# A change to a kernel

A Trainium2 kernel in raw Bass. Each change is traced through the code before it is run; then its result is given, and at the end why.

## The inputs

From the reference program:

~~~python
kernel_name = 'mk_conv_attn_hybrid_d2_conv_nchw512_r4_289ad9'
~~~

The reference program's inputs, by name, type and shape:

~~~text
x: float32 [16, 128, 16, 16]
L0_conv_Wq: float32 [16, 128]
L0_conv_bq: float32 [16]
L0_conv_Wk: float32 [16, 128]
L0_conv_bk: float32 [16]
L0_conv_Wv: float32 [128, 128]
L0_conv_bv: float32 [128]
L0_conv_gamma: float32 [1]
L1_attn_Wq: float32 [128, 128]
L1_attn_Wk: float32 [128, 128]
L1_attn_Wv: float32 [128, 128]
L1_attn_Wo: float32 [128, 128]
L1_ffn_router_w: float32 [128, 8]
L1_ffn_router_b: float32 [8]
L1_ffn_w1: float32 [8, 128, 256]
L1_ffn_b1: float32 [8, 256]
L1_ffn_wg: float32 [8, 256, 256]
L1_ffn_bg: float32 [8, 256]
L1_ffn_wv: float32 [8, 256, 256]
L1_ffn_bv: float32 [8, 256]
L1_ffn_w2: float32 [8, 256, 128]
L1_ffn_b2: float32 [8, 128]
~~~

## The kernel

This version passes the check below. Parts that the changes do not touch are left out, as marked.

~~~python
from contextlib import ExitStack
import concourse.bass as bass
import numpy as np
from concourse import mybir
F32 = mybir.dt.float32
F32R = mybir.dt.float32r
BF16 = mybir.dt.bfloat16
U32 = mybir.dt.uint32
I32 = mybir.dt.int32
ALU = mybir.AluOpType
ACT = mybir.ActivationFunctionType
AX = mybir.AxisListType
B = 16
C = 128
N = 256
P = 128
TPB = N // P
NT = B * TPB
TOK = B * N
KD = 16
H = 8
HD = 16
E = 8
TOP = 2
FF = 256
GN_EPS = 1e-5
LN_EPS = 1e-5
SCALE = 0.25
RING = 3
ROW_RING = 4
STACK = 6 * HD
QROWS = STACK + 3
LOADS = 6
PART = 32
ROW = C + 2
PAIR = 2 * P
SLOTS = TOK + PAIR
MAXT = TOK // PAIR
ST = 39
assert ST >= (TOP * TOK + E * (PAIR - 1)) // PAIR
LANES = 12
WORDS = -(-ST // 8)
ROUTE = 22
GN = ((0, 1), (1, 4), (4, 8), (8, B))
RAMP = 4
LAST_GROUP = RAMP + 1
EXPERT_AT = {2: 4, 3: 5, 4: 7, 5: 9, 6: 12, 7: 16}
SPARE = ST - TOP * TOK // PAIR
PADS = E + SPARE
FIRST_COLS = (("gavg", P), ("ident", P), ("wkv", C + KD), ("wq", KD), ("bkv", C + KD), ("bq", 1), ("gamma", 1))
LATER_COLS = (("lower", P), ("awq", C), ("awk", C), ("awv", C), ("awo", 2 * C), ("rw", E), ("rb", E),
              ("target", 2 * NT), ("prefer", E), ("first_slot", E), ("step", MAXT), ("upto", E * E),
              ("tile_no", ST), ("powers", 8))
N_FIRST = sum(n for _, n in FIRST_COLS)
N_COLS = N_FIRST + sum(n for _, n in LATER_COLS)
def need(eng, sem, items, per=1, cap=None):
    v = items * per
    if isinstance(v, int):
        if cap is not None:
            v = min(v, cap * per)
        if v <= 0:
            return
    eng.wait_ge(sem, v)
def done(eng, sem, images, per=1, extra=0):
    v = images * per + extra
    if isinstance(v, int):
        v = min(v, B * per)
        if v <= 0:
            return
    eng.wait_ge(sem, v)
def waits_after(eng, met, waits, most=None):
# ... lines 72 to 81 left out
    for w, v in zip(waits, values):
        if not isinstance(v, int) or v > 0:
            eng.wait_ge(w[0], v)
def done_after(eng, met, *waits):
    waits_after(eng, met, waits, B)
def need_after(eng, met, *waits):
    waits_after(eng, met, waits)
def part(t, a):
    return t[:, a:6 - a:5 - 2 * a, :]
def halves(t):
    return t[:].rearrange("p (a n) -> p a n", a=2)
def live(b):
    return not isinstance(b, int) or 0 <= b < B
def within(j):
    return not isinstance(j, int) or 0 <= j < ST
def pick(t, i, n=1):
    return t[:, bass.ds(i, n), :].rearrange("p a n -> p (a n)")
def front(b):
    return RAMP <= b < B
def steps(eng, step, last, first=RAMP - 1):
    for t in range(first, last):
        step(t, t % 2)
def expert_words(eng, packed):
    return [eng.value_load(packed[0:1, g:g + 1], min_val=0, max_val=E ** 8 - 1) for g in range(WORDS)]
def expert_of(eng, words, j):
    return eng.snap((words[j // 8] // E ** (j % 8)) % E)
# ... lines 108 to 123 left out
def hybrid_block(nc, x, cols, w1_t, b1, wg, bg, wv, bv2, w2, b2, pad, out):
    ctx = ExitStack()
    with ctx:
        def sb(name, shape, dt=F32):
            return ctx.enter_context(nc.sbuf_tensor(name, shape, dt))
        def ps(name, shape, dt=F32):
            return ctx.enter_context(nc.psum_tensor(name, shape, dt))
        def sem(name):
            return ctx.enter_context(nc.semaphore(name))
        X = sb("X", [P, B, N])
        T = sb("T", [P, NT, C])
        A = sb("A", [P, E, 2 * FF])
# ... lines 136 to 138 left out
        cs = sb("cs", [P, N_COLS])
        idb = sb("idb", [P, P], BF16)
        tri = sb("tri", [P, P], BF16)
        ones = sb("ones", [P, P], BF16)
# ... lines 143 to 159 left out
        ag1 = [sb(f"ag1{p}", [P, TPB, 2]) for p in range(2)]
        nm1 = [sb(f"nm1{p}", [P, TPB]) for p in range(2)]
        ve1 = [sb(f"ve1{p}", [P, TPB]) for p in range(2)]
        rs1 = [sb(f"rs1{p}", [P, TPB]) for p in range(2)]
        nb1 = [sb(f"nb1{p}", [P, TPB]) for p in range(2)]
        tn1 = [sb(f"tn1{p}", [P, TPB, C]) for p in range(2)]
        xnT = [sb(f"xnT{p}", [P, N]) for p in range(2)]
# ... lines 167 to 170 left out
        mrest = [sb(f"mrest{p}", [P, H * TPB]) for p in range(2)]
        mparts = [sb(f"mparts{p}", [P, 3, H * TPB], BF16) for p in range(2)]
        mrow = [sb(f"mrow{p}", [3 * H * TPB, P], BF16) for p in range(2)]
        oT = [sb(f"oT{p}", [P, 16, 32]) for p in range(2)]
        rden = [sb(f"rden{p}", [P, 16]) for p in range(2)]
# ... lines 176 to 224 left out
        MX = [ps(f"MX{i}", [P, 2, N]) for i in range(2)]
        EX = [ps(f"EX{i}", [P, 2, N]) for i in range(2)]
        PV = ps("PV", [P, 2, N])
        W = [ps(f"W{i}", [P, 512]) for i in range(3)]
        scr = nc.dram_tensor("qk_parts", (B, 6, P, N), BF16, kind="Internal").ap()
        slots = nc.dram_tensor("slots", (E * SLOTS + SPARE * PAIR, ROW), F32, kind="Internal").ap()
        res = nc.dram_tensor("res", (TOP * TOK + PADS * PAIR, C), F32, kind="Internal").ap()
# ... lines 232 to 248 left out
        def pair_of_rows(t, flat):
            return t[:].rearrange(flat)[:, 0:2 * ROW].rearrange("p (k c) -> p k c", c=ROW)
# ... lines 251 to 280 left out
        fin = [t[:].rearrange("p r n -> p (r n)").bitcast(F32)[:, 0:B // 2 * N].rearrange("p (b n) -> p b n", n=N)
               for t in (qst, kst)]
        names = """awo_ld one_ld x_ld0 x_ld1 x_ld2 x_ld3 warm_ok f_ld c_ld z_pool z_dve g_bn g_ag g_sq g_m2 g_mm g_all g_sqm g_var
            g_eps g_rstd g_shift idb_ok xn_ok xs_ok kv_mm kv_ok q_mm q_ok vk_mm vk_ok out_mm x1_ok
            t1_mm T_ok bn1 agg1 nm1_ok ve1_ok rs1_ok nb1_ok tn1_ok t2_mm xnT_ok qk_mm hi_ok rest_ok
            mid_ok lo_ok v_mm v_ok vaug_ok parts_st stack_ld mx_mm mx_ok mp0 mr0 mp1 mp2 mT_mm mT_ok
            mrow_ld ex_mm ex_ok pv_mm oT_ok rden_ok onrm_ok ao_ok wo_mm t2_ok bn2 agg2 nm2_ok ve2_ok
            rs2_ok nb2_ok tn2_ok t3_mm x2T_ok rt_mm lg_ok z_cum ones_ok w_ld fold_ld0 fold_ld1 fold_ld2 fold_ld3 fold_ld4 fold_ld5 fold_ld6 fold_ld7 bgv_ld bgvT_mm bgvT_ok
            fold_mm A_ok fbias_mm brow_ok browT_mm bias_ok route lexp_ok rank_mm copy_ok tag_ok gate_ok
            row_st0 row_st1 row_st2 row_st3 cend_ok cnt_mm cnt_ok tab tab_ok pad_st pad2_st slot_ld0 slot_ld1
            slot_ld2 slot_ld3 slot_ld4 slot_ld5 slot_ld6 slot_ld7 slot_ld8 slot_ld9 slot_ld10 slot_ld11 xT_mm xT_ok Ae_ok gate_mm val_mm sg_ok gT_ok
# ... lines 292 to 294 left out
        def pad_slots(eng, experts, pad_ok):
            eng.wait_ge(s["cnt_ok"], 1)
            for e in experts:
                n_e = eng.value_load(cnt_i[0:1, e:e + 1], min_val=0, max_val=TOK)
                eng.dma_start(slots[bass.ds(n_e + e * SLOTS, PAIR), :], pad[e]).then_inc(s[pad_ok], 16)
        def rows_sent(eng, b):
            if b >= 0:
                eng.wait_ge(s[f"row_st{b % ROW_RING}"], 16 * TOP * TPB * (b // ROW_RING + 1))
        block = ctx.enter_context(nc.Block())
        @block.sync
        def _(sp):
            def load_images(g):
                lo, hi = GN[g]
                sp.dma_start(X[:, lo:hi, :], x[lo:hi].rearrange("b c n -> c b n")).then_inc(s[f"x_ld{g}"], 16)
            def load_expert(e):
                if e >= 4:
                    sp.wait_ge(s["xn_ok"], 4 * (e - 3))
                    sp.wait_ge(s["xs_ok"], 4 * (e - 3))
                sp.dma_start(fold_1[e], w1_t[e].rearrange("(k f) d -> f k d", f=P)).then_inc(s[f"fold_ld{e}"], 16)
                for n, w in enumerate((wg, wv)):
                    sp.dma_start(fold_w[e][:, :, n * FF:(n + 1) * FF], w[e].rearrange("(k f) n -> f k n", f=P)
                                 ).then_inc(s[f"fold_ld{e}"], 16)
# ... lines 317 to 328 left out
            def step(t, p):
                b, q = t - 4, p
                if live(b):
                    ring = b % RING if isinstance(b, int) else sp.snap(b % RING)
                    done(sp, s["mT_ok"], b + 1)
                    for part in range(3):
                        d = qst[STACK + part:STACK + part + 1, bass.ds(ring, 1), :]
                        sp.dma_start(d.rearrange("p o (r t) -> p (o r) t", t=P),
                                     mrow[q][part * H * TPB:(part + 1) * H * TPB, :]
                                     ).then_inc(s["mrow_ld"], 16)
                b = t - 2
                if live(b):
                    ring = b % RING if isinstance(b, int) else sp.snap(b % RING)
                    done_after(sp, (s["x_ld0"], 16), (s["parts_st"], b + 1, 16),
                               (s["ex_mm"], b - RING + 1, H))
                    src = scr[bass.ds(b, 1)].rearrange("o a (d h) t -> (o a d) h t", h=H)
# ... lines 345 to 406 left out
                             fin[2 * g // (B // 2)][:, b:b + 2, :]).then_inc(s["out_st"], 16)
            sp.wait_ge(s["out_st"], 16 * B // 2)
        @block.gpsimd
        def _(pool):
            pool.memset(neg_half[:], -0.5).then_inc(s["z_pool"], 1)
            for p in range(2):
                pool.memset(vaug[p][:], 0.0).then_inc(s["z_pool"], 1)
            pool.wait_ge(s["z_pool"], 3)
            for p in range(2):
                pool.memset(vaug[p][:, :, :, HD:HD + 1], 1.0).then_inc(s["z_pool"], 1)
            def group_roots(lo, hi, again):
                pool.wait_ge(s["g_eps"], again + 1)
                pool.tensor_tensor(grstd[:, lo:hi], gvar[:, lo:hi], neg_half[:, lo:hi],
                                   ALU.pow).then_inc(s["g_rstd"], 1)
            group_roots(*GN[0], 0)
            pool.wait_ge(s["z_pool"], 5)
            pool.wait_ge(s["g_rstd"], 1)
            pool.memset(ones[:], 1.0).then_inc(s["ones_ok"], 1)
            met = (s["z_pool"], 5)
            def scatter_rows(b, q, n):
                done_after(pool, met, (s["route"], b + 1, ROUTE), (s["copy_ok"], b + 1),
                           (s["tag_ok"], b + 1), (s["gate_ok"], b + 1))
                for k in range(TPB):
                    pool.indirect_dma_start(
                        out=slots, out_offset=bass.IndirectOffsetOnAxis(ap=dest[q][:, n, k:k + 1], axis=0),
                        in_=rows[b % ROW_RING][:, n, k, :], in_offset=None
                        ).then_inc(s[f"row_st{b % ROW_RING}"], 16)
            def lo_parts(b, q):
                done(pool, s["mid_ok"], b + 1)
                done(pool, s["parts_st"], b - 1, 16)
                pool.tensor_tensor(part(parts[q], 2), halves(rest[q]), part(parts[q], 1),
                                   ALU.subtract).then_inc(s["lo_ok"], 1)
            def root_of_t(b):
                root(b, b % 2, nm1, ve1, rs1, nb1, "nm1_ok", "ve1_ok", "rs1_ok", "nb1_ok", "tn1_ok")
            def step(t, p):
                o = 1 - p
                b, q = t - 5, o
                if live(b):
                    done(pool, s["rden_ok"], b + 1)
                    done(pool, s["ao_ok"], b - 1)
                    pool.tensor_tensor(onrm[q][:].rearrange("p b (g d) -> p g b d", g=2),
                                       oT[q][:, :, 0:HD].rearrange("p (g b) d -> p g b d", g=2),
                                       rden[q][:].rearrange("p (g b o) -> p g b o", g=2, o=1).broadcast_to([P, 2, 8, HD]),
                                       ALU.mult).then_inc(s["onrm_ok"], 1)
                if live(t - 7):
                    scatter_rows(t - 7, o, 0)
                if live(t - 1):
                    lo_parts(t - 1, o)
                if live(t - 7):
                    scatter_rows(t - 7, o, 1)
                b, q = t - 3, o
                if live(b):
                    m = mneg[q][:].rearrange("p h k -> p (h k)")
                    done_after(pool, met, (s["mx_ok"], b + 1, H), (s["mT_mm"], b - 1))
                    pool.tensor_scalar(mparts[q][:, 0, :], m, 1.0, 0.0, ALU.mult, ALU.add).then_inc(s["mp0"], 1)
                    done(pool, s["mp0"], b + 1)
                    pool.tensor_tensor(mrest[q][:], m, mparts[q][:, 0, :], ALU.subtract).then_inc(s["mr0"], 1)
                    done_after(pool, met, (s["mr0"], b + 1))
                    pool.tensor_scalar(mparts[q][:, 1, :], mrest[q][:], 1.0, 0.0, ALU.mult,
                                       ALU.add).then_inc(s["mp1"], 1)
                    done(pool, s["mp1"], b + 1)
                    pool.tensor_tensor(mparts[q][:, 2, :], mrest[q][:], mparts[q][:, 1, :],
                                       ALU.subtract).then_inc(s["mp2"], 1)
                if t == LAST_GROUP:
                    group_roots(*GN[3], 3)
                b, q = t, p
                if front(b):
                    root(b, q, nm1, ve1, rs1, nb1, "nm1_ok", "ve1_ok", "rs1_ok", "nb1_ok", "tn1_ok")
                b, q = t - 5, o
                if live(b):
                    root(b, q, nm2, ve2, rs2, nb2, "nm2_ok", "ve2_ok", "rs2_ok", "nb2_ok", "tn2_ok")
            def root(b, q, nm, ve, rs, nb, nm_ok, ve_ok, rs_ok, nb_ok, used):
                done(pool, s[used], b - 1, TPB)
                done(pool, s[ve_ok], b + 1)
                pool.tensor_tensor(rs[q][:], ve[q][:], neg_half[:, 0:TPB], ALU.pow).then_inc(s[rs_ok], 1)
                done(pool, s[nm_ok], b + 1)
                done(pool, s[rs_ok], b + 1)
                pool.tensor_tensor(nb[q][:], nm[q][:], rs[q][:], ALU.mult).then_inc(s[nb_ok], 1)
            group_roots(*GN[1], 1)
            root_of_t(0)
            lo_parts(0, 0)
            root_of_t(1)
            group_roots(*GN[2], 2)
            root_of_t(2)
            lo_parts(1, 1)
            root_of_t(3)
            steps(pool, step, B + 7)
            for j in range(ST):
                for k in range(2):
                    pool.wait_ge(s["ys_ok"], 2 * j + k + 1)
                    pool.indirect_dma_start(
                        out=res, out_offset=bass.IndirectOffsetOnAxis(ap=target[j % LANES][:, k, :], axis=0),
                        in_=ys[j % 4][:, k, :], in_offset=None).then_inc(s[f"res_st{j % 4}"], 16)
        @block.scalar
        def _(act):
            act.dma_start(cs[:, 0:N_FIRST], cols[:, 0:N_FIRST]).then_inc(s["f_ld"], 16)
            act.wait_ge(s["z_pool"], 1)
            act.activation(warm[:], neg_half[:, 0:1], ACT.Exp).then_inc(s["warm_ok"], 1)
            def head_exp(b, h):
                done(act, s["ex_mm"], b, H, h + 1)
                done(act, s["pv_mm"], b - 1, 2, h // 4 + 1)
                act.activation(prob[:, h, :, :], EX[h % 2][:], ACT.Exp, scale=SCALE).then_inc(s["ex_ok"], 1)
            def norm_x(b, p):
                for g in range(len(GN)):
                    if b == GN[g][0]:
                        act.wait_ge(s["g_shift"], 2 * (g + 1))
                done(act, s["q_mm"], b - 1)
                act.activation(xn[p][:], pick(X, b), ACT.Identity, scale=grstd[:, bass.ds(b, 1)],
                               bias=gshift[:, bass.ds(b, 1)]).then_inc(s["xn_ok"], 1)
            def norm_plus_x(b, p):
                done(act, s["x1_ok"], b - 1)
                act.activation(xs[p][:], pick(X, b), ACT.Identity, scale=grstd1[:, bass.ds(b, 1)],
                               bias=gshift[:, bass.ds(b, 1)]).then_inc(s["xs_ok"], 1)
            def layer_norm(b, q, rs, nb, tn, nb_ok, tn_ok, used):
                done_after(act, (s["c_ld"], 16), (s[nb_ok], b + 1), (s[used], b - 1))
                for k in range(TPB):
                    act.activation(tn[:, k, :], pick(T, TPB * b + k), ACT.Identity, scale=rs[q][:, k:k + 1],
                                   bias=nb[q][:, k:k + 1]).then_inc(s[tn_ok], 1)
            def first_norm(b, q):
                layer_norm(b, q, rs1, nb1, tn1[q], "nb1_ok", "tn1_ok", "t2_mm")
            def normed_columns(b, q):
                done(act, s["t2_mm"], b + 1)
                done(act, s["v_mm"], b - 1)
                act.copy(xnT[q][:], W[0][:, 0:N]).then_inc(s["xnT_ok"], 1)
            def vk_columns(b, q):
                done(act, s["vk_mm"], b + 1)
                done(act, s["out_mm"], b - 1)
                act.activation(vkz[q][0:KD, :], W[1][0:KD, 0:C], ACT.Copy,
                               scale=gamma_c).then_inc(s["vk_ok"], 1)
            def query(b, q, bank):
                done(act, s["q_mm"], b + 1)
                act.activation(qz[q][0:KD, :], bank, ACT.Identity, bias=bq_c).then_inc(s["q_ok"], 1)
            def rows_of_t(b):
                done(act, s["t1_mm"], b + 1)
                act.copy(pick(T, TPB * b, TPB), W[2][:, 0:N]).then_inc(s["T_ok"], 1)
            def hi_parts(b, q):
                done(act, s["qk_mm"], b + 1)
                done(act, s["parts_st"], b - 1, 16)
                act.copy(part(parts[q], 0), halves(W[0])).then_inc(s["hi_ok"], 1)
            def mid_parts(b, q):
                done(act, s["rest_ok"], b + 1)
                act.copy(part(parts[q], 1), halves(rest[q])).then_inc(s["mid_ok"], 1)
            def values(b, bank):
                done(act, s["v_mm"], b + 1)
                done(act, s["vaug_ok"], b - RING + 1)
                act.copy(pick(vring, b % RING), bank).then_inc(s["v_ok"], 1)
            def folded(*experts):
                for e in experts:
                    act.wait_ge(s["fold_mm"], e + 1)
                    act.copy(pick(A, e), (EX[1] if e < 2 else MX[e % 2])[:].rearrange("p a n -> p (a n)")).then_inc(s["A_ok"], 1)
            def step(t, p):
                o = 1 - p
                e = live(t - 4)
                if live(t - 1):
                    first_norm(t - 1, o)
                if t == RAMP - 1:
                    folded(0)
                b, q = t - 6, p
                if live(b):
                    rows_sent(act, b - ROW_RING)
                    layer_norm(b, q, rs2, nb2, rows2[b % ROW_RING], "nb2_ok", "tn2_ok", "t3_mm")
                if live(t - 1):
                    normed_columns(t - 1, o)
                if front(t):
                    vk_columns(t, p)
                b, q = t - 6, p
                if live(b):
                    done(act, s["t3_mm"], b + 1)
                    done(act, s["rt_mm"], b - 1)
                    act.copy(x2T[q][:], W[2][:, 0:N]).then_inc(s["x2T_ok"], 1)
                if live(t - 1):
                    hi_parts(t - 1, o)
                if front(t):
                    query(t, p, W[2][0:KD, 0:N])
                if t < RAMP:
                    norm_x(t + 1, o)
                    norm_plus_x(t + 1, o)
                b, q = t - 6, p
                if live(b):
                    done(act, s["tn2_ok"], b + 1, TPB)
                    r = rows[b % ROW_RING]
                    act.copy(r[:, 1, :, 0:C], r[:, 0, :, 0:C]).then_inc(s["copy_ok"], 1)
                    act.copy(r[:, :, :, C + 1].bitcast(U32), tgt[:, :, bass.ds(TPB * b, TPB)]).then_inc(s["tag_ok"], 1)
                if live(t - 1):
                    mid_parts(t - 1, o)
                b, q = t - 4, p
                if live(b):
                    done(act, s["v_ok"], b + 1)
                    done(act, s["pv_mm"], b - 1, 2)
                    act.copy(vaug[q][:, :, :, 0:HD].rearrange("p k h d -> p (k h) d"),
                             pick(vring, b % RING).rearrange("p (r d) -> p r d", d=HD)
                             ).then_inc(s["vaug_ok"], 1)
                if live(t - 1):
                    values(t - 1, W[2][:, 0:N])
                if t == B + 3:
                    for h in range(3):
                        head_exp(t - 4, h)
                b, q = t - 6, p
                if live(b):
                    done(act, s["route"], b, ROUTE, 1)
                    for k in range(TPB):
                        act.activation(lexp[q][:, k, :], lg[q][:, k, :], ACT.Exp,
                                       bias=lneg[q][:, k, :]).then_inc(s["lexp_ok"], 1)
                if e and t != B + 3:
                    for h in range(3):
                        head_exp(t - 4, h)
                if front(t):
                    rows_of_t(t)
                if e:
                    head_exp(t - 4, 3)
                    head_exp(t - 4, 4)
                if e:
                    head_exp(t - 4, 5)
                if t >= RAMP and live(t + 1):
                    norm_x(t + 1, o)
                if e:
                    head_exp(t - 4, 6)
                if e:
                    head_exp(t - 4, 7)
                if t >= RAMP and live(t + 1):
                    norm_plus_x(t + 1, o)
                if t == RAMP - 1:
                    folded(1)
                b, q = t - 3, o
                if live(b):
                    done(act, s["mT_mm"], b + 1)
                    done(act, s["mrow_ld"], b - 1, 48)
                    act.copy(mrow[q][:], W[2][0:3 * H * TPB, 0:P // 2].bitcast(BF16)).then_inc(s["mT_ok"], 1)
                if t == B + 4:
                    folded(2)
                if t == B + 5:
                    folded(3, 4)
            act.wait_ge(s["f_ld"], 16)
            act.dma_start(cs[:, N_FIRST:], cols[:, N_FIRST:]).then_inc(s["c_ld"], 16)
            norm_x(0, 0)
            norm_plus_x(0, 0)
            spare_q, spare_v = EX[0][0:KD, 0, :], PV[:, 0, :]
            query(0, 0, spare_q)
            vk_columns(0, 0)
            rows_of_t(0)
            norm_x(1, 1)
            first_norm(0, 0)
            normed_columns(0, 0)
            query(1, 1, spare_q)
            vk_columns(1, 1)
            norm_plus_x(1, 1)
            hi_parts(0, 0)
            norm_x(2, 0)
            rows_of_t(1)
            mid_parts(0, 0)
            values(0, spare_v)
            norm_plus_x(2, 0)
            query(2, 0, spare_q)
            vk_columns(2, 0)
            norm_x(3, 1)
            rows_of_t(2)
            norm_plus_x(3, 1)
            first_norm(1, 1)
            query(3, 1, spare_q)
            normed_columns(1, 1)
            vk_columns(3, 1)
            hi_parts(1, 1)
            rows_of_t(3)
            mid_parts(1, 1)
            values(1, spare_v)
            steps(act, step, B + 6)
            pad_slots(act, range(E // 2, E), "pad2_st")
            folded(5, 6, 7)
            act.wait_ge(s["tab_ok"], 2)
            words = expert_words(act, packed)
            act.wait_ge(s["lo_ok"], B)
            act.wait_ge(s["fold_mm"], E)
            act.wait_ge(s["fbias_mm"], E)
            act.wait_ge(s["bias_ok"], 2)
            for j in range(-2, ST + 1):
                i, q = j + 2, j % 2
                if within(i):
                    need(act, s["xT_mm"], i + 1)
                    need(act, s["val_mm"], i - 1)
                    act.copy(xT[q][:], MX[q][:, 0, :]).then_inc(s["xT_ok"], 1)
                i, q = j, j % 2
                if within(i):
# ... lines 689 to 703 left out
            for n, bank in enumerate(banks):
                act.wait_ge(s["fin_mm"], n + 1)
                act.copy(pick(fin[n // 4], 2 * (n % 4), 2), bank).then_inc(s["fin_ok"], 1)
        @block.vector
        def _(dve):
# ... lines 709 to 712 left out
            def channel_stats(lo, hi):
                for b in range(lo, hi):
                    for g in range(len(GN)):
                        if b == GN[g][0]:
                            dve.wait_ge(s[f"x_ld{g}"], 16)
                    dve.bn_stats(gstat[:, b, :], X[:, b, :]).then_inc(s["g_bn"], 1)
            def channel_moments(lo, hi, again):
                dve.wait_ge(s["g_bn"], hi)
                for b in range(lo, hi):
                    dve.bn_aggr(gagg[:, b, :], gstat[:, b, :]).then_inc(s["g_ag"], 1)
                dve.wait_ge(s["g_ag"], hi)
                v = slice(lo, hi)
                dve.tensor_tensor(gtmp[:, v], gagg[:, v, 0], gagg[:, v, 0], ALU.mult).then_inc(s["g_sq"], 1)
                dve.wait_ge(s["g_sq"], again + 1)
                dve.tensor_tensor(gagg[:, v, 1], gagg[:, v, 1], gtmp[:, v], ALU.add).then_inc(s["g_m2"], 1)
            def group_variance(lo, hi, again, means=None):
                v = slice(lo, hi)
                if means is None:
                    means = MX[0][:, 0, 2 * lo:2 * hi]
                dve.wait_ge(s["g_mm"], again + 1)
                dve.tensor_copy(gall[:, v, :].rearrange("p b k -> p (b k)"), means).then_inc(s["g_all"], 1)
                dve.wait_ge(s["g_all"], again + 1)
                dve.tensor_tensor(gtmp[:, v], gall[:, v, 0], gall[:, v, 0], ALU.mult).then_inc(s["g_sqm"], 1)
                dve.wait_ge(s["g_sqm"], again + 1)
                dve.tensor_tensor(gvar[:, v], gall[:, v, 1], gtmp[:, v], ALU.subtract).then_inc(s["g_var"], 1)
                dve.wait_ge(s["g_var"], again + 1)
                dve.tensor_scalar(gvar[:, v], gvar[:, v], GN_EPS, None, ALU.add).then_inc(s["g_eps"], 1)
            def group_scales(lo, hi, again):
                v = slice(lo, hi)
                dve.wait_ge(s["g_rstd"], again + 1)
                dve.scalar_tensor_tensor(gshift[:, v], gall[:, v, 0], -1.0, grstd[:, v], ALU.mult,
                                         ALU.mult).then_inc(s["g_shift"], 1)
                dve.tensor_scalar(grstd1[:, v], grstd[:, v], 1.0, None, ALU.add).then_inc(s["g_shift"], 1)
# ... lines 746 to 749 left out
            dve.wait_ge(s["f_ld"], 16)
            dve.tensor_copy(idb[:], ident).then_inc(s["idb_ok"], 1)
            dve.wait_ge(s["z_cum"], 2)
            def over(v, n):
                return v.broadcast_to([P, v.shape[1], n])
            def along(v, k):
                return v.rearrange("p (o n) -> p o n", o=1).broadcast_to([P, k, v.shape[1]])
            def router(b, q):
                n = [0]
                def did(ins):
                    n[0] += 1
                    ins.then_inc(s["route"], 1)
                def wait():
                    done(dve, s["route"], b, ROUTE, n[0])
                did(dve.tensor_reduce(lneg[q][:], lg[q][:], AX.X, ALU.max, negate=True))
                yield
# ... lines 766 to 802 left out
                dve.tensor_copy(rows[b % ROW_RING][:, :, :, C], gates[q][:].rearrange("p c k o -> p c (k o)")
                                ).then_inc(s["gate_ok"], 1)
                assert n[0] == ROUTE - 4
                yield
            def send_to_slots(b, q):
                done(dve, s["rank_mm"], b + 1)
                dve.tensor_tensor(slot[q][:], W[2][:, 0:TPB * E].rearrange("p (k e) -> p k e", k=TPB),
                                  along(first_slot, TPB), ALU.add).then_inc(s["route"], 1)
                done(dve, s["route"], b, ROUTE, ROUTE - 3)
                for c in range(2):
                    dve.tensor_tensor(pickd[q][:, c], onehot[q][:, c], slot[q][:], ALU.mult).then_inc(s["route"], 1)
                rows_sent(dve, b - 2)
                done(dve, s["route"], b, ROUTE, ROUTE - 1)
                with nc.allow_low_precision(reason="slots are whole numbers, summed in float32"):
                    dve.tensor_reduce(dest[q][:].rearrange("p c k -> p (c k)"),
                                      pickd[q][:].rearrange("p c k e -> p (c k) e"), AX.X,
                                      ALU.add).then_inc(s["route"], 1)
            met = (s["x_ld0"], 16)
            def row_max(b, p, c):
                k, pair = c // 4, c % 4
                done(dve, s["mx_mm"], b, H, c + 1)
                if c == 0:
                    done(dve, s["mp2"], b - 1)
                dve.tensor_reduce(mneg[p][:, 2 * pair:2 * pair + 2, k], MX[c % 2][:], AX.X, ALU.max,
                                  negate=True).then_inc(s["mx_ok"], 1)
            def stats(b, q, st, ag, ve, nm, ready, bn, agg, ve_ok, nm_ok, used, route):
                done_after(dve, met, (s[ready], b + 1))
                for k in range(TPB):
                    dve.bn_stats(st[q][:, k, :], pick(T, TPB * b + k)).then_inc(s[bn], 1)
                next(route, None)
                for k in range(TPB):
                    done_after(dve, met, (s[used], b - 1), (s[bn], b, TPB, k + 1))
                    dve.bn_aggr(ag[q][:, k, :], st[q][:, k, :]).then_inc(s[agg], 1)
                next(route, None)
                done(dve, s[agg], b + 1, TPB)
                dve.tensor_scalar(ve[q][:], ag[q][:, :, 1], LN_EPS, None, ALU.add).then_inc(s[ve_ok], 1)
                dve.tensor_scalar(nm[q][:], ag[q][:, :, 0], -1.0, None, ALU.mult).then_inc(s[nm_ok], 1)
            def key_values(b, q):
                done(dve, s["kv_mm"], b + 1)
                done(dve, s["vk_mm"], b - 1)
                dve.tensor_tensor(kvT[q][:], W[1][:, 0:TPB * (C + KD)].rearrange("p (k n) -> p k n", k=TPB),
                                  bkv_b.rearrange("p (o n) -> p o n", o=1).broadcast_to([P, TPB, C + KD]),
                                  ALU.add).then_inc(s["kv_ok"], 1)
            def first_sum(b, q):
                done(dve, s["out_mm"], b + 1)
                done(dve, s["xs_ok"], b + 1)
                done(dve, s["t1_mm"], b - 1)
                dve.tensor_tensor(x1[q][:], W[1][:, 0:N], xs[q][:], ALU.add).then_inc(s["x1_ok"], 1)
            def first_stats(b, q, route):
                stats(b, q, st1, ag1, ve1, nm1, "T_ok", "bn1", "agg1", "ve1_ok", "nm1_ok", "nb1_ok", route)
            def remainder(b, q):
                done(dve, s["hi_ok"], b + 1)
                done(dve, s["lo_ok"], b - 1)
                dve.tensor_tensor(halves(rest[q]), halves(W[0]), part(parts[q], 0),
                                  ALU.subtract).then_inc(s["rest_ok"], 1)
            def bias_rows(i):
                dve.wait_ge(s["lo_ok"], B)
                dve.wait_ge(s["fbias_mm"], 4 * i + 4)
                dve.tensor_copy(brow[i], EX[i][:].rearrange("p a n -> p (a n)")).then_inc(s["brow_ok"], 1)
            def bias_columns(i):
                dve.wait_ge(s["browT_mm"], i + 1)
                v = EX[i][:].rearrange("p a n -> p (a n)").rearrange("p (e m r) -> p e m r", e=E // 2, r=32)
                dve.tensor_tensor(bias[:, 4 * i:4 * i + 4, :].rearrange("p e (n k) -> p e n k", n=2),
                                  v[:, :, :, 0].rearrange("p e (n k) -> p e n k", n=2),
                                  bgv[:, 4 * i:4 * i + 4], ALU.add).then_inc(s["bias_ok"], 1)
            def step(t, p):
                o = 1 - p
                m = live(t - 3)
                def row_maxima(*cs):
                    if m:
                        for c in cs:
                            row_max(t - 3, o, c)
                row_maxima(0)
                if front(t):
                    key_values(t, p)
                if live(t - 7):
# ... lines 879 to 882 left out
                if live(b):
                    done(dve, s["pv_mm"], b + 1, 2)
                    done(dve, s["onrm_ok"], b - 1)
                    dve.transpose(oT[q][:].rearrange("p a r -> p (a r)"),
                                  PV[:].rearrange("p a n -> p (a n)")).then_inc(s["oT_ok"], 1)
                    done(dve, s["oT_ok"], b + 1)
                    dve.reciprocal(rden[q][:], oT[q][:, :, HD]).then_inc(s["rden_ok"], 1)
                if t == B + 3:
                    dve.wait_ge(s["bgvT_mm"], 1)
                    dve.tensor_copy(bgvT[:], MX[1][:, 0, 0:4 * E]).then_inc(s["bgvT_ok"], 1)
                    dve.wait_ge(s["bgvT_ok"], 1)
                row_maxima(1, 2)
                b, q = t - 5, o
                if live(b):
                    done(dve, s["onrm_ok"], b + 1)
                    done(dve, s["wo_mm"], b - 1)
                    dve.transpose(ao[q][:],
                                  onrm[q][:].rearrange("p a r -> p (a r)")).then_inc(s["ao_ok"], 1)
                if live(t - 1):
                    remainder(t - 1, o)
                if t == LAST_GROUP:
                    group_variance(*GN[3], 3, W[1][:, 0:2 * (B - GN[3][0])])
                b, q = t - 6, p
                if live(b):
                    done(dve, s["rt_mm"], b + 1)
                    dve.tensor_tensor(lg[q][:], W[1][:, 0:TPB * E].rearrange("p (k e) -> p k e", k=TPB),
                                      along(rb_b, TPB), ALU.add).then_inc(s["lg_ok"], 1)
                    done(dve, s["lg_ok"], b + 1)
                    route = router(b, q)
                else:
                    route = iter(())
                def maximum(c):
                    next(route, None)
                    row_maxima(c)
                    next(route, None)
                next(route, None)
                row_maxima(3, 4)
                if front(t):
                    first_sum(t, p)
                if t == LAST_GROUP + 1:
                    group_scales(*GN[3], 3)
                maximum(5)
                next(route, None)
                b, q = t - 5, o
                if live(b):
                    done(dve, s["wo_mm"], b + 1)
                    dve.tensor_tensor(pick(T, TPB * b, TPB), pick(T, TPB * b, TPB), W[0][:, 0:N],
                                      ALU.add).then_inc(s["t2_ok"], 1)
                maximum(6)
                next(route, None)
                maximum(7)
                if front(t):
                    first_stats(t, p, route)
                b, q = t - 5, o
                if live(b):
                    stats(b, q, st2, ag2, ve2, nm2, "t2_ok", "bn2", "agg2", "ve2_ok", "nm2_ok", "nb2_ok", route)
                if t in (LAST_GROUP - 2, LAST_GROUP - 1):
                    lo, hi = GN[3]
                    channel_stats(*((lo, (lo + hi) // 2), ((lo + hi) // 2, hi))[t - LAST_GROUP + 2])
                if t == LAST_GROUP - 1:
                    channel_moments(*GN[3], 3)
                for _ in route:
                    pass
                if t == B + 4:
                    bias_rows(0)
            key_values(0, 0)
            channel_stats(*GN[1])
            channel_moments(*GN[1], 1)
            first_sum(0, 0)
            group_variance(*GN[1], 1)
            first_stats(0, 0, iter(()))
            group_scales(*GN[1], 1)
            key_values(1, 1)
            channel_stats(*GN[2])
            first_sum(1, 1)
            remainder(0, 0)
            key_values(2, 0)
            first_stats(1, 1, iter(()))
            first_sum(2, 0)
            channel_moments(*GN[2], 2)
            key_values(3, 1)
            group_variance(*GN[2], 2)
            first_stats(2, 0, iter(()))
            group_scales(*GN[2], 2)
            first_sum(3, 1)
            remainder(1, 1)
            first_stats(3, 1, iter(()))
            dve.wait_ge(s["c_ld"], 16)
            dve.tensor_copy(tri[:], col["lower"]).then_inc(s["idb_ok"], 1)
            steps(dve, step, B + 7)
            n_tab = [0]
            def tab(ins):
                n_tab[0] += 1
                ins.then_inc(s["tab"], 1)
                dve.wait_ge(s["tab"], n_tab[0])
            dve.tensor_tensor(cend[:], cum[1][:, 1], mask[1][:, 1], ALU.add).then_inc(s["cend_ok"], 1)
            dve.wait_ge(s["cnt_mm"], 1)
            dve.wait_ge(s["pv_mm"], 2 * B)
            tab(dve.tensor_copy(cnt[:], W[0][:, 0:E]))
            dve.tensor_copy(cnt_i[:], cnt[:]).then_inc(s["cnt_ok"], 1)
            tab(dve.tensor_tensor(cmp_, cnt[:].rearrange("p (e o) -> p e o", o=1).broadcast_to([P, E, MAXT]),
                                  along(slot_step, E), ALU.is_gt))
            tab(dve.tensor_reduce(tiles_e[:], cmp_, AX.X, ALU.add))
            tab(dve.tensor_tensor(upto[:], along(tiles_e[:], E), upto_c.rearrange("p (a b) -> p a b", a=E),
# ... lines 987 to 1038 left out
        def _(pe):
            def group_means(lo, hi, again, means=None):
                pe.wait_ge(s["g_m2"], again + 1)
                if means is None:
                    means = MX[0][:, 0, 2 * lo:2 * hi]
                pe.matmul(means, gavg, gagg[:, lo:hi, :].rearrange("p b k -> p (b k)"),
                          start=True, stop=True).then_inc(s["g_mm"], 1)
# ... lines 1046 to 1048 left out
            def stack(t, b, h, lo=0, n=N, rows=STACK):
                v = t[0:rows, bass.ds(b % RING, 1), h * N + lo:h * N + lo + n]
                return v.rearrange("p o n -> p (o n)")
            def max_scores(b, c):
                k, pair = c // 4, c % 4
                if c == 0:
                    done(pe, s["stack_ld"], b + 1, 16 * LOADS)
                done(pe, s["mx_ok"], b, H, c - 1)
                if b == 0 and c == 0:
                    pe.wait_ge(s["g_all"], 3)
                for u in range(2):
                    h = 2 * pair + u
                    mm = pe.matmul(MX[c % 2][:, u, :], stack(qst, b, h, k * P, P), stack(kst, b, h),
                                   start=True, stop=True)
                mm.then_inc(s["mx_mm"], 1)
            def exp_scores(b, h):
                if h == 0:
                    done(pe, s["mrow_ld"], b + 1, 48)
                done(pe, s["ex_ok"], b, H, h - 1)
                for k in range(TPB):
                    mm = pe.matmul(EX[h % 2][:, k, :], stack(kst, b, h, k * P, P, QROWS),
                                   stack(qst, b, h, rows=QROWS), start=True, stop=True)
                mm.then_inc(s["ex_mm"], 1)
            def weigh(b, q, g):
                if g == 0:
                    done(pe, s["vaug_ok"], b + 1)
                    done(pe, s["oT_ok"], b)
                done(pe, s["ex_ok"], b, H, 4 * g + 4)
                for k in range(TPB):
                    for j in range(4):
                        mm = pe.matmul(PV[32 * j:32 * j + 32, g, :], vaug[q][:, k, 4 * g + j, :],
                                       prob[:, 4 * g + j, k, :], start=(k == 0), stop=(k == TPB - 1))
                mm.then_inc(s["pv_mm"], 1)
            def key_values(b, q):
                done(pe, s["xn_ok"], b + 1)
                done(pe, s["x1_ok"], b)
                for k in range(TPB):
                    mm = pe.matmul(W[1][:, k * (C + KD):(k + 1) * (C + KD)], xn[q][:, k * P:(k + 1) * P],
                                   wkv, start=True, stop=True)
                mm.then_inc(s["kv_mm"], 1)
            def query(b, q, bank):
                if b < RAMP:
                    done(pe, s["q_ok"], b)
                pe.matmul(bank, wq, xn[q][:], start=True, stop=True).then_inc(s["q_mm"], 1)
            def value_by_key(b, q):
                done(pe, s["kv_ok"], b + 1)
                for k in range(TPB):
                    mm = pe.matmul(W[1][0:KD, 0:C], kvT[q][:, k, C:C + KD], kvT[q][:, k, 0:C],
                                   start=(k == 0), stop=(k == TPB - 1))
                mm.then_inc(s["vk_mm"], 1)
            def conv_output(b, q):
                done(pe, s["vk_ok"], b + 1)
                done(pe, s["q_ok"], b + 1)
                pe.matmul(W[1][:, 0:N], vkz[q][:], qz[q][:], start=True, stop=True).then_inc(s["out_mm"], 1)
            def rows_of_t(b, q):
                done(pe, s["x1_ok"], b + 1)
                if b < RAMP:
                    done(pe, s["T_ok"], b)
                for k in range(TPB):
                    mm = pe.transpose(W[2][:, k * P:(k + 1) * P], x1[q][:, k * P:(k + 1) * P], ident)
                mm.then_inc(s["t1_mm"], 1)
            def normed_columns(b, q):
                done(pe, s["tn1_ok"], b + 1, TPB)
                for k in range(TPB):
                    mm = pe.transpose(W[0][:, k * P:(k + 1) * P], tn1[q][:, k, :], ident)
                mm.then_inc(s["t2_mm"], 1)
            def query_keys(b, q):
                done(pe, s["xnT_ok"], b + 1)
                pe.matmul(W[0][:, 0:N], awq, xnT[q][:], start=True, stop=True)
                pe.matmul(W[0][:, N:2 * N], awk, xnT[q][:], start=True, stop=True).then_inc(s["qk_mm"], 1)
            def values(b, q, bank):
                if b < RAMP:
                    done(pe, s["v_ok"], b)
                for k in range(TPB):
                    mm = pe.matmul(bank[:, k * C:(k + 1) * C], xnT[q][:, k * P:(k + 1) * P], awv,
                                   start=True, stop=True)
                mm.then_inc(s["v_mm"], 1)
            def projection(b, q):
                done(pe, s["ao_ok"], b + 1)
                done(pe, s["rest_ok"], b + 5)
                done(pe, s["t2_ok"], b)
                for k in range(TPB):
                    mm = pe.matmul(W[0][:, k * C:(k + 1) * C], ao[q][:, k * P:(k + 1) * P], awo[:],
                                   start=True, stop=True)
                mm.then_inc(s["wo_mm"], 1)
# ... lines 1134 to 1141 left out
                        pe.wait_ge(s["A_ok"], max(2, e - 1))
                    if e == 3:
                        pe.wait_ge(s["bgvT_ok"], 1)
                bank = EX[1] if early else MX[e % 2]
                mm = pe.matmul(bank[:].rearrange("p a n -> p (a n)"), fold_1[e][:, k, :], fold_w[e][:, k, :],
                               start=(k == 0), stop=(k == FF // P - 1))
                if k == FF // P - 1:
                    mm.then_inc(s["fold_mm"], 1)
            def fold_whole(*experts):
                for e in experts:
                    for k in range(FF // P):
                        fold(e, k)
            def fold_bias(*experts):
                for e in experts:
                    pe.wait_ge(s[f"fold_ld{e}"], 48)
                    pe.wait_ge(s["ex_ok"], B * H)
                    i, at = e // 4, e % 4 * P
                    for k in range(FF // P):
                        for n in range(4):
                            mm = pe.matmul(EX[i][32 * n:32 * n + 32].rearrange("p a n -> p (a n)")[:, at:at + P],
                                           b1c[:, e, k:k + 1].broadcast_to([P, 32]),
                                           fold_w[e][:, k, n * P:(n + 1) * P],
                                           start=(k == 0), stop=(k == FF // P - 1))
                    mm.then_inc(s["fbias_mm"], 1)
            def bias_to_columns(i):
                pe.wait_ge(s["brow_ok"], i + 1)
                for n in range(4):
                    mm = pe.transpose(EX[i][:].rearrange("p a n -> p (a n)")[:, n * P:(n + 1) * P],
                                      brow[i][:, n * P:(n + 1) * P], ident)
                mm.then_inc(s["browT_mm"], 1)
            def step(t, p):
                o = 1 - p
                def maxima(*cs):
                    if live(t - 3):
                        for c in cs:
                            max_scores(t - 3, c)
                def exps(*hs):
                    if live(t - 4):
                        for h in hs:
                            exp_scores(t - 4, h)
                maxima(0)
                if front(t):
                    key_values(t, p)
                if t == RAMP:
                    pe.wait_ge(s["z_pool"], 5)
                    pe.wait_ge(s["one_ld"], 16)
                    pe.wait_ge(s["ones_ok"], 1)
                    pe.wait_ge(s["idb_ok"], 2)
                    pe.wait_ge(s["A_ok"], 2)
                    pe.wait_ge(s["awo_ld"], 16 * 8)
                b, q = t - 4, p
                if live(b):
                    done_after(pe, (s["c_ld"], 16), (s["mp2"], b + 1), (s["T_ok"], t), (s["v_ok"], t - 1))
                    pe.transpose(W[2][0:3 * H * TPB, 0:P // 2].bitcast(BF16),
                                 mparts[q][:].rearrange("p a r -> p (a r)"), idb[:]).then_inc(s["mT_mm"], 1)
                if live(t - 5):
                    weigh(t - 5, o, 1)
                b, q = t - 7, o
                if live(b):
                    done(pe, s["route"], b, ROUTE, ROUTE - 4)
                    done(pe, s["T_ok"], t)
                    done(pe, s["mT_ok"], t - 3)
                    pe.matmul(W[2][:, 0:TPB * E], tri[:], mask[q][:].rearrange("p k e -> p (k e)"),
                              start=True, stop=False)
                    pe.matmul(W[2][:, 0:TPB * E], ones[:], cum[q][:].rearrange("p k e -> p (k e)"),
                              start=False, stop=True).then_inc(s["rank_mm"], 1)
                if live(t - 1):
                    done(pe, s["t2_ok"], t - 5)
                    normed_columns(t - 1, o)
                maxima(1)
                if front(t):
                    value_by_key(t, p)
                maxima(2)
                b, q = t - 6, p
                if live(b):
                    done(pe, s["tn2_ok"], b + 1, TPB)
                    done(pe, s["T_ok"], t)
                    done(pe, s["mT_ok"], t - 3)
                    done(pe, s["route"], t - 7, ROUTE, ROUTE - 3)
                    for k in range(TPB):
                        mm = pe.transpose(W[2][:, k * P:(k + 1) * P], rows2[b % ROW_RING][:, k, :], ident)
                    mm.then_inc(s["t3_mm"], 1)
                if t == B + 4:
                    fold(2, 0)
                if t == B + 3:
                    pe.wait_ge(s["bgv_ld"], 48)
                    pe.wait_ge(s["mx_ok"], B * H)
                    pe.transpose(MX[1][:, 0, 0:4 * E], bgvr[:], ident[0:4 * E, 0:4 * E]).then_inc(s["bgvT_mm"], 1)
                if live(t - 1):
                    query_keys(t - 1, o)
                if front(t):
                    done(pe, s["x2T_ok"], t - 5)
                    done(pe, s["T_ok"], t)
                    done(pe, s["mT_ok"], t - 3)
                    query(t, p, W[2][0:KD, 0:N])
                if t == LAST_GROUP:
                    done(pe, s["vk_ok"], t + 1)
                    group_means(*GN[3], 3, W[1][:, 0:2 * (B - GN[3][0])])
                b, q = t - 6, p
                if live(b):
                    done(pe, s["x2T_ok"], b + 1)
                    done(pe, s["vk_ok"], t + 1)
                    done(pe, s["x1_ok"], t)
                    for k in range(TPB):
                        mm = pe.matmul(W[1][:, k * E:(k + 1) * E], x2T[q][:, k * P:(k + 1) * P], rw,
                                       start=True, stop=True)
                    mm.then_inc(s["rt_mm"], 1)
                if t == B + 4:
                    fold(2, 1)
                    projection(t - 5, o)
                    fold_bias(*range(E))
                if t == B + 5:
                    bias_to_columns(0)
                    bias_to_columns(1)
                    fold_whole(3, 4)
                maxima(3)
                if live(t - 1):
                    done(pe, s["q_ok"], t + 1)
                    done(pe, s["x2T_ok"], t - 5)
                    if t == RAMP - 1:
                        pe.wait_ge(s["T_ok"], RAMP)
                    values(t - 1, o, W[2][:, 0:N])
                maxima(4)
                exps(0)
                if front(t):
                    done(pe, s["lg_ok"], t - 5)
                    if t == LAST_GROUP:
# ... lines 1269 to 1275 left out
                maxima(6)
                if front(t):
                    done(pe, s["v_ok"], t)
                    rows_of_t(t, p)
                exps(3)
# ... lines 1281 to 1295 left out
            query(1, 1, spare_q)
            pe.wait_ge(s["c_ld"], 16)
            normed_columns(0, 0)
            value_by_key(1, 1)
# ... lines 1300 to 1373 left out
def kernel(**inputs):
# ... lines 1375 to 1378 left out
    def by_head(w):
        return w.T.reshape(C, H, HD).transpose(0, 2, 1).reshape(C, C)
# ... lines 1381 to 1399 left out
    for name, v in arrays.items():
        arrays[name] = v = np.ascontiguousarray(v)
        aps[name] = nc.dram_tensor(f"in_{name}", v.shape, mybir.dt.from_np(v.dtype), kind="ExternalInput").ap()
    out = nc.dram_tensor("out_0_dram", (B, C, N), F32, kind="ExternalOutput").ap()
# ... lines 1404 to 1407 left out
~~~

## The check

Each version is built for the chip and then run in the instruction-level simulator with its race detector on. The run must end, and the outputs must be finite and agree with the reference within bounds. A version can fail by a data race, a semaphore race, a deadlock, NaN or inf, wrong values, a read of memory that it has not written, or a refusal by the build. The simulator fills memory that was never written with NaN and refuses most reads of bytes that still belong to an earlier tile. The race detector takes semaphore waits and drains, with what follows from them, as order. Queue order serves between TensorE's matmuls and transposes, except in the row-tile case below; on another engine it does not order a compute instruction's write after an earlier compute instruction's read, whatever the distance. It also counts as data races, when nothing orders them, two engines on one PSUM bank and 32-partition quadrant, reads included; two matmuls from different row tiles of one tiling mode into one bank and quadrant; and two Pool instructions in which different Q7 cores both read or both write the same 16 partitions, the cores being counted from each operand's start partition. A wait on an engine's compute instruction covers its earlier compute instructions. Most reads of SBUF or PSUM bytes last written under another tensor's name are refused, padding included.

## Change 1, to the kernel above

~~~diff
--- before.py
+++ after.py
@@ -454,6 +454,9 @@
                     lo_parts(t - 1, o)
                 if live(t - 7):
                     scatter_rows(t - 7, o, 1)
+                b, q = t, p
+                if front(b):
+                    root(b, q, nm1, ve1, rs1, nb1, "nm1_ok", "ve1_ok", "rs1_ok", "nb1_ok", "tn1_ok")
                 b, q = t - 3, o
                 if live(b):
                     m = mneg[q][:].rearrange("p h k -> p (h k)")
@@ -469,9 +472,6 @@
                                        ALU.subtract).then_inc(s["mp2"], 1)
                 if t == LAST_GROUP:
                     group_roots(*GN[3], 3)
-                b, q = t, p
-                if front(b):
-                    root(b, q, nm1, ve1, rs1, nb1, "nm1_ok", "ve1_ok", "rs1_ok", "nb1_ok", "tn1_ok")
                 b, q = t - 5, o
                 if live(b):
                     root(b, q, nm2, ve2, rs2, nb2, "nm2_ok", "ve2_ok", "rs2_ok", "nb2_ok", "tn2_ok")
@@ -561,6 +561,11 @@
                     first_norm(t - 1, o)
                 if t == RAMP - 1:
                     folded(0)
+                b, q = t - 4, p
+                if live(b):
+                    done(act, s["mT_mm"], b + 1)
+                    done(act, s["mrow_ld"], b - 1, 48)
+                    act.copy(mrow[q][:], W[2][0:3 * H * TPB, 0:P // 2].bitcast(BF16)).then_inc(s["mT_ok"], 1)
                 b, q = t - 6, p
                 if live(b):
                     rows_sent(act, b - ROW_RING)
@@ -627,11 +632,6 @@
                     norm_plus_x(t + 1, o)
                 if t == RAMP - 1:
                     folded(1)
-                b, q = t - 3, o
-                if live(b):
-                    done(act, s["mT_mm"], b + 1)
-                    done(act, s["mrow_ld"], b - 1, 48)
-                    act.copy(mrow[q][:], W[2][0:3 * H * TPB, 0:P // 2].bitcast(BF16)).then_inc(s["mT_ok"], 1)
                 if t == B + 4:
                     folded(2)
                 if t == B + 5:
@@ -930,9 +930,9 @@
                                       ALU.add).then_inc(s["t2_ok"], 1)
                 maximum(6)
                 next(route, None)
-                maximum(7)
                 if front(t):
                     first_stats(t, p, route)
+                maximum(7)
                 b, q = t - 5, o
                 if live(b):
                     stats(b, q, st2, ag2, ve2, nm2, "t2_ok", "bn2", "agg2", "ve2_ok", "nm2_ok", "nb2_ok", route)
@@ -1189,18 +1189,13 @@
                     pe.wait_ge(s["idb_ok"], 2)
                     pe.wait_ge(s["A_ok"], 2)
                     pe.wait_ge(s["awo_ld"], 16 * 8)
-                b, q = t - 4, p
-                if live(b):
-                    done_after(pe, (s["c_ld"], 16), (s["mp2"], b + 1), (s["T_ok"], t), (s["v_ok"], t - 1))
-                    pe.transpose(W[2][0:3 * H * TPB, 0:P // 2].bitcast(BF16),
-                                 mparts[q][:].rearrange("p a r -> p (a r)"), idb[:]).then_inc(s["mT_mm"], 1)
                 if live(t - 5):
                     weigh(t - 5, o, 1)
                 b, q = t - 7, o
                 if live(b):
                     done(pe, s["route"], b, ROUTE, ROUTE - 4)
                     done(pe, s["T_ok"], t)
-                    done(pe, s["mT_ok"], t - 3)
+                    done(pe, s["mT_ok"], t - 4)
                     pe.matmul(W[2][:, 0:TPB * E], tri[:], mask[q][:].rearrange("p k e -> p (k e)"),
                               start=True, stop=False)
                     pe.matmul(W[2][:, 0:TPB * E], ones[:], cum[q][:].rearrange("p k e -> p (k e)"),
@@ -1209,6 +1204,12 @@
                     done(pe, s["t2_ok"], t - 5)
                     normed_columns(t - 1, o)
                 maxima(1)
+                b, q = t - 4, p
+                if live(b):
+                    done_after(pe, (s["c_ld"], 16), (s["mp2"], b + 1), (s["T_ok"], t), (s["v_ok"], t - 1))
+                    done(pe, s["route"], t - 7, ROUTE, ROUTE - 3)
+                    pe.transpose(W[2][0:3 * H * TPB, 0:P // 2].bitcast(BF16),
+                                 mparts[q][:].rearrange("p a r -> p (a r)"), idb[:]).then_inc(s["mT_mm"], 1)
                 if front(t):
                     value_by_key(t, p)
                 maxima(2)
~~~

### Trace

1. The hunks, in order.
 - Pool: `root(b, q, nm1, ...)` for b=t moves ahead of the `mparts` block for b=t-3.
 - ACT: the `mrow[q]` copy out of W[2] leaves the end of step t (b=t-3, q=o) for a place after `first_norm(t - 1)` (b=t-4, q=p).
 - DVE: `first_stats(t, p, route)` moves ahead of `maximum(7)`.
 - PE: the `mparts` transpose into W[2] (b=t-4) moves behind rank, `normed_columns` and `maxima(1)`, and gains a `route` wait. The rank `mT_ok` wait drops from t-3 to t-4.

2. Image coverage of the ACT copy. ACT runs `steps(act, step, B + 6)`, t=3..21. The old block took b=0..15 at t=3..18, and the new one takes them at t=4..19. Parity: b=t-4 has the parity of t, so `q=p` is the same buffer as in PE's `mparts[q]` and SP's `mrow[q]`. Nothing is skipped or doubled.

3. W[2] across rank and transpose, t=10. Rank for b=3 waits `mT_ok` 6, so image 5, transposed at step 9, has been read. The transpose of image 6 now follows rank. DVE reads rank's result in `send_to_slots`, whose slot add is increment 19. The added wait is (t-7)*22+19 = 85, exactly that add for b=3. It covers the DVE read. For t=6 the value is -3 and the wait is skipped; no rank exists then.

4. Next W[2] writer. At t=10 `t3` waits `mT_ok` 7, which is image 6. At t=4 and 5 the next writer is `query(t, p, W[2]...)`, also behind `mT_ok` t-3. At t=16..19 `t3` is live and waits likewise.

5. The transpose used to carry `(s["v_ok"], t - 1)` in front of rank. Does rank still follow ACT's read of `values(t-2)`? In front steps `rows_of_t` waited `v_ok`. At t=17 it did not run in step 16: `values(15)` is the last W[2] writer there, and rank for b=10 waits only `T_ok` 16, `mT_ok` 13 and route. However, `weigh(12, o, 1)` stands before rank and waits `ex_ok` 12*8+8=104. That increment is `head_exp(12, 7)` in ACT step 16, issued after `values(15, ...)`. A wait on a compute instruction covers that engine's earlier compute instructions, so the read is ordered. At t=18..20 the x2T read from the step before was waited for by PE's own `x2T_ok` b+1 ahead of the router matmul, as at t=21 and 22.

6. Can the early ACT copy block what PE needs first? At t=10 PE needs `tn1_ok` 20 (`first_norm(9)`, issued before the copy), `ex_ok`, `T_ok` 10 and `v_ok` 9 from ACT step 9, and `mp2` 7 from Pool step 9. `maxima(1)` needs `mx_ok` 56, from DVE step 9. The slot add comes from DVE step t. The left-out lines 879 to 882 hold its call, between `key_values` and the PV transpose; the exact text is unseen. `hi_parts`, `tn2` and `x2T` are requested by PE only after the transpose. No cycle appears.

7. mrow to scores. SP's `mrow_ld` for image t-4 waits `mT_ok` t-3, now met early in ACT step t. `exp_scores(t-4, 0)` needs it after `maxima(4)`, and `head_exp` follows the copy on ACT. At t=19 `head_exp(15, h)` also stands behind it. For the shared semaphore, image b-1 is sent only after its transpose, which follows PE's `mrow_ld` wait for image b-2 one step earlier. Increments of two images therefore do not mix below a wait's threshold.

8. DVE order. `first_stats(t)` waits `T_ok` t+1. ACT's `rows_of_t(t)` needs `t1_mm` and heads 0..2; PE issues `rows_of_t` after `maxima(6)`, whose wait is for the c=5 maximum. None needs maximum 7. The route generator still advances in sequence, so counts `n[0]` hold.

9. Pool order. `root(t)` waits `ve_ok` t+1 and `nm_ok` from DVE step t, while DVE there needs no `mp2` of image t-3: `row_max` c=0 waits `mp2` b-1. `mparts` then waits all `mx_ok` for t-3, met by maximum 7. Its WAR wait `mT_mm` b-1 names image t-5, transposed at PE step t-1. `group_roots(*GN[3], 3)` at t=5 waits `g_eps` 4, produced earlier in DVE step 5, and is asked for at step 6.

10. Weighing: no failure is found. The riskiest access is rank's write to W[2] at t=17 without the former `v_ok` wait, closed by `done(pe, s["ex_ok"], b, H, 4 * g + 4)` in `weigh`. The new transpose after rank is closed by the added route wait. The residual doubt lies in the unseen DVE and SP lines. The forecast is a pass.

Verdict before the run: it passes the check (chance of passing: 88 in 100).

### Result

The version passed the check. It also gave the right result on a Trainium2 chip.

## Why change 1 passed

A near version deadlocked:

~~~text
DeadlockException: Deadlock detected!
simulate(): machine quiescent with 13 timeline(s) still parked — deadlock:
  Core 0: PE waits for ACT, ACT waits for PE.
  Core 0: PE is stuck at I-8581 (Matmult, kernel.py:1199): mT_ok (Sem161) is 3 and must be >= 4. ACT I-2461 (TensorCopy, kernel.py:568) would add 1, but comes 1 instruction after I-2460, where ACT is stuck; 12 more instructions would add to it.
  Core 0: ACT is stuck at I-2460 (EventSemaphore, just before kernel.py:568): mT_mm (Sem160) is 3 and must be >= 4. PE I-8595 (Matmult, kernel.py:1211) would add 1, but comes 9 instructions after I-8581, where PE is stuck; 12 more instructions would add to it.
[cut]
~~~

From that version to this one:

~~~diff
--- before.py
+++ after.py
@@ -1196,5 +1196,5 @@
                     done(pe, s["route"], b, ROUTE, ROUTE - 4)
                     done(pe, s["T_ok"], t)
-                    done(pe, s["mT_ok"], t - 3)
+                    done(pe, s["mT_ok"], t - 4)
                     pe.matmul(W[2][:, 0:TPB * E], tri[:], mask[q][:].rearrange("p k e -> p (k e)"),
                               start=True, stop=False)
~~~

The rule comes from the code: the engines run their queues in order, so a wait on a count that only a later instruction of the same queue can lead to never ends. After the change, PE issues the transpose of image t-4 behind the rank matmuls. Rank may therefore ask only for copies through image t-5, and `done(pe, s["mT_ok"], t - 4)` does so.

At t=7 rank needs `mT_ok` 3, which covers images 0 to 2. PE then reaches the image 3 transpose, `mT_mm` becomes 4, and ACT copies it.

The near version kept `t - 3`. Its message shows PE stuck at the rank matmul I-8581 with `mT_ok` at 3 and 4 needed. ACT is stuck just before the copy I-2461 with `mT_mm` at 3 and 4 needed. PE's I-8595, the transpose, stands behind I-8581. That is a cycle of two.

Count t-4 also suffices for the bytes that `mT_ok` guards: image t-5 has the last `mparts` transpose into W[2] before rank. The transpose now follows rank in the same bank, and the added `done(pe, s["route"], t - 7, ROUTE, ROUTE - 3)` makes it wait for DVE's slot add, which reads rank's result. No run shown removes that wait.

The trace in hindsight. The forecast was right. Step 3 decided the bytes: 6 at t=10 covers image 5, and 3*22+19 = 85 is the slot add. It tested the lowered count only as sufficient. Step 6 found no cycle but never named `mT_ok` t-3 ahead of rank as the cycle avoided.

Step 8 is false in "whose wait is for the c=5 maximum": `done(pe, s["mx_ok"], b, H, c - 1)` with c=6 adds 5, which is met by maxima 0 to 4, so the last is c=4. Its conclusion stands.

Step 6 leaned on a left-out call for the slot add, and step 10 kept doubt over unseen DVE and SP lines. The pass settles that these do not deadlock or race in the simulator; the chip run separately gave the right result.

To carry over. When a producer is moved behind another user of the same PSUM bank and quadrant on one queue, recount each wait that stood after it and now stands before it: the count must no longer include the moved instruction's own result, yet must still cover the last earlier one, and the moved write needs a wait for the reader of what it now overwrites, both unless earlier waits and drains, with what follows from them, already give that order.
